# A change to a kernel

A Trainium2 kernel in raw Bass. Each change is traced through the code before it is run; then its result is given, and at the end why.

## The inputs

From the reference program:

~~~python
kernel_name = 'mk_flamingo_gated_d4_seqx_r4_73cd3e'
~~~

The reference program's inputs, by name, type and shape:

~~~text
x: float32 [16, 128, 256]
ctx_1024: float32 [16, 128, 256]
mask_BxSxS2_ik1: int32 [16, 128, 128]
g_xattn: float32 [4]
g_ffn: float32 [4]
L0_ffn_norm1_w: float32 [256]
L0_ffn_Wq: float32 [256, 256]
L0_ffn_Wk: float32 [256, 64]
L0_ffn_Wv: float32 [256, 64]
L0_ffn_Wo: float32 [256, 256]
L0_ffn_norm2_w: float32 [256]
L0_ffn_router_w: float32 [256, 8]
L0_ffn_router_b: float32 [8]
L0_ffn_W1: float32 [8, 256, 1024]
L0_ffn_b1: float32 [8, 1024]
L0_ffn_W2: float32 [8, 256, 1024]
L0_ffn_b2: float32 [8, 1024]
L0_ffn_W3: float32 [8, 1024, 256]
L0_ffn_b3: float32 [8, 256]
L1_xattn_Wq: float32 [256, 256]
L1_xattn_bq: float32 [256]
L1_xattn_Wk: float32 [256, 256]
L1_xattn_bk: float32 [256]
L1_xattn_Wv: float32 [256, 256]
L1_xattn_bv: float32 [256]
L1_xattn_Wo: float32 [256, 256]
L1_xattn_bo: float32 [256]
L1_ffn_sg_w: float32 [512, 256]
L1_ffn_su_w: float32 [512, 256]
L1_ffn_sd_w: float32 [256, 512]
L1_ffn_router_w: float32 [8, 256]
L1_ffn_routing_bias: float32 [8]
L1_ffn_wg: float32 [8, 512, 256]
L1_ffn_wu: float32 [8, 512, 256]
L1_ffn_wd: float32 [8, 256, 512]
L2_xattn_w_sim: float32 [768]
L2_xattn_b_sim: float32 [1]
L2_xattn_W_qv: float32 [1024, 256]
L2_xattn_b_qv: float32 [256]
L2_ffn_clip_x: float32 [1]
L2_ffn_clip_down: float32 [1]
L2_ffn_w_gate: float32 [704, 256]
L2_ffn_w_up: float32 [704, 256]
L2_ffn_w_down: float32 [256, 704]
L3_xattn_gamma: float32 [256]
L3_xattn_beta: float32 [256]
L3_ffn_Wg: float32 [4, 256]
L3_ffn_bg: float32 [4]
L3_ffn_Wi: float32 [1024, 256]
L3_ffn_Wo: float32 [256, 1024]
L3_ffn_A: float32 [4, 4, 256]
L3_ffn_B: float32 [4, 1024, 4]
~~~

## The kernel

This version passes the check below. Parts that the changes do not touch are left out, as marked.

~~~python
from contextlib import ExitStack
import numpy as np
import concourse.bass as bass
from concourse import mybir
ALU = mybir.AluOpType
ACT = mybir.ActivationFunctionType
AX = mybir.AxisListType.X
F32 = mybir.dt.float32
BF16 = mybir.dt.bfloat16
I32 = mybir.dt.int32
U32 = mybir.dt.uint32
B, S, D = 16, 128, 256
P = 128
KD = D // P
T = B * S
NH, DH = 16, 16
# ... lines 17 to 30 left out
def shape_constants():
# ... lines 32 to 44 left out
    c[:, C_HEAD:C_HEAD + 8] = (t[:, None] // DH) == np.arange(8)[None, :]
# ... lines 46 to 55 left out
def build(nc, I, out, first, last):
# ... lines 57 to 59 left out
    def sb_in(ctx, name, shape, dt=F32):
        return ctx.enter_context(nc.sbuf_tensor(name, shape, dt))
# ... lines 62 to 71 left out
    with top:
        X = sb_in(top, "X", [P, B, D])
# ... lines 74 to 84 left out
        PS = top.enter_context(nc.psum_tensor("PS", [P, NB, BANK], F32))
# ... lines 86 to 113 left out
        def layernorm(tag, rms=False, src=None):
# ... lines 115 to 117 left out
            with nc.Block() as block:
                @block.vector
                def _(dve):
# ... lines 121 to 129 left out
                    c.step(nc.vector.reciprocal(RSTD[:, :], SMALL[:, 1, :]))
# ... lines 131 to 133 left out
                    if rms:
# ... lines 135 to 141 left out
                        nc.vector.reciprocal(SMALL[:, 3, :], SMALL[:, 1, :]).then_inc(s_ok, 1)
# ... lines 143 to 184 left out
                        act.wait_ge(s_tr, i + 1)
                        nc.scalar.copy(target(i), bank(i, src.dtype)).then_inc(s_odd, 1)
        def stream(tag, jobs, matmuls, on_dve, on_act, before=None):
            s_full, s_even, s_odd = sem(f"{tag}_full"), sem(f"{tag}_emptied_dve"), sem(f"{tag}_emptied_act")
            with nc.Block() as block:
                @block.tensor
                def _(pe):
                    if before is not None:
                        before(pe)
                    for j in range(jobs):
                        if j >= NB:
                            pe.wait_ge(s_odd if j % 2 else s_even, (j - NB) // 2 + 1)
                        matmuls(j, PS[:, j % NB, :]).then_inc(s_full, 1)
                @block.vector
                def _(dve):
                    if before is not None:
                        before(dve)
                    for j in range(0, jobs, 2):
                        dve.wait_ge(s_full, j + 1)
                        on_dve(j, PS[:, j % NB, :]).then_inc(s_even, 1)
                @block.scalar
                def _(act):
                    if before is not None:
                        before(act)
                    for j in range(1, jobs, 2):
                        act.wait_ge(s_full, j + 1)
                        on_act(j, PS[:, j % NB, :]).then_inc(s_odd, 1)
        def project_cols(tag, W, srcT, dst, bias=None, scale=1.0, before=None, chunks=KD):
            blocks = T // BANK
            def mm(j, bank):
                c, n = divmod(j, blocks)
                for k in range(KD):
                    ins = nc.tensor.matmul(bank, W[:, k, c * P:(c + 1) * P], srcT[:, k, n * BANK:(n + 1) * BANK],
                                           start=(k == 0), stop=(k == KD - 1))
                return ins
            def target(j):
                c, n = divmod(j, blocks)
                return dst[:, c, n * BANK:(n + 1) * BANK]
            def on_dve(j, bank):
                c = j // blocks
                if bias is None:
                    return nc.vector.tensor_copy(target(j), bank)
                return nc.vector.tensor_scalar(target(j), bank, bias[:, c:c + 1], None, ALU.add)
            def on_act(j, bank):
                c = j // blocks
                if bias is None:
                    return nc.scalar.copy(target(j), bank)
                return nc.scalar.activation(target(j), bank, ACT.Identity, bias=bias[:, c:c + 1])
            stream(tag, chunks * blocks, mm, on_dve, on_act, before)
        def decay_layer():
            with ExitStack() as c:
                SQ = sb_in(c, "l0x_SQ", [P, B, D])
                R = sb_in(c, "l0x_R", [P, B, D])
                s_sq, s_r, s_t, s_x = sem("l0x_sq"), sem("l0x_r"), sem("l0x_t"), sem("l0x_x")
                with nc.Block() as block:
                    @block.scalar
                    def _(act):
                        for j in range(B // 2):
                            nc.scalar.activation(SQ[:, 2 * j:2 * j + 2, :], CTX[:, 2 * j:2 * j + 2, :],
                                                 ACT.Square).then_inc(s_sq, 1)
                    @block.tensor
                    def _(pe):
                        for j in range(B // 2):
                            pe.wait_ge(s_sq, j + 1)
                            nc.tensor.matmul(PS[:, j, :], CONST[:, C_DECAY:C_DECAY + P], SQ[:, 2 * j:2 * j + 2, :],
                                             start=True, stop=True).then_inc(s_r, 1)
                    @block.vector
                    def _(dve):
                        for j in range(B // 2):
                            two = slice(2 * j, 2 * j + 2)
                            dve.wait_ge(s_r, j + 1)
                            nc.vector.tensor_tensor(R[:, two, :], PS[:, j, :].rearrange("p (b d) -> p b d", b=2),
                                                    Z[:, two, :], ALU.mult).then_inc(s_t, 1)
                            dve.wait_ge(s_t, j + 1)
                            nc.vector.scalar_tensor_tensor(out=X[:, two, :], in0=R[:, two, :],
                                                           scalar=GATES[:, 0:1], in1=X[:, two, :],
                                                           op0=ALU.mult, op1=ALU.add).then_inc(s_x, 1)
        def attention_core(tag, QT, KT, V, AO, groups, causal):
            with ExitStack() as c:
                QR = sb_in(c, f"{tag}_QR", [P, 4, P])
# ... lines 265 to 271 stand in the diff
                (s_cm, s_kbd, s_s, s_max, s_shift, s_exp, s_turn, s_pt, s_pv, s_rd, s_ao, s_q) = (
                    sem(f"{tag}_{n}") for n in names_)
                SC = lambda u: PS[:, u % 4, :]
                TP = lambda u: PS[:, 4 + u % 2, :]
                O = lambda b: PS[:, 6 + b % 2, 0:NH * 17].rearrange("p (h e) -> p h e", e=17)
                UNITS = 4 * B
                STEP = 8
                def turns(eng, body):
                    for j in range(STEP):
                        body(0, j)
                    with eng.Fori(1, UNITS // STEP) as i:
                        for j in range(STEP):
                            body(i, j)
                begun = lambda i, j, n: not isinstance(i, int) or STEP * i + j >= n
                with nc.Block() as block:
                    @block.gpsimd
                    def _(pool):
                        def unit(i, j):
                            if j % 2:
                                return
                            chunk, ring, slot = (j // 2) % 2, (j // 2) % 4, (j // 2) % 4
                            tok = (2 * i + j // 4) * S
                            if begun(i, j, 8):
                                pool.wait_ge(s_s, 8 * i + j - 6)
                            nc.gpsimd.tensor_copy(QR[:, ring, :], QT[:, chunk, bass.ds(tok, S)]).then_inc(s_q, 1)
                            nc.gpsimd.tensor_tensor(
                                KBD[:, slot, :, :],
                                KT[:, chunk, bass.ds(tok, S)].rearrange("p (o s) -> p o s", o=1)
                                .broadcast_to([P, 8, S]),
                                CONST[:, C_HEAD:C_HEAD + 8].rearrange("p (h o) -> p h o", o=1)
                                .broadcast_to([P, 8, S]),
                                ALU.mult).then_inc(s_kbd, 1)
                        turns(pool, unit)
                    @block.tensor
                    def _(pe):
                        if causal:
                            pe.wait_ge(s_cm, 1)
                        def scores(i, j):
                            u = 8 * i + j
                            if j % 2 == 0:
                                pe.wait_ge(s_q, 4 * i + j // 2 + 1)
                                pe.wait_ge(s_kbd, 4 * i + j // 2 + 1)
                            if begun(i, j, 4):
                                pe.wait_ge(s_shift, u - 3)
                            if causal:
                                nc.tensor.matmul(SC(j), IDB[:, :], CM[:, :, :], start=True, stop=False)
                            nc.tensor.matmul(SC(j), QR[:, (j // 2) % 4, :],
                                             KBD[:, (j // 2) % 4, 4 * (j % 2):4 * (j % 2) + 4, :],
                                             start=not causal, stop=True).then_inc(s_s, 1)
                        def turn(i, j):
                            u = 8 * i + j
                            pe.wait_ge(s_exp, u + 1)
                            if begun(i, j, 2):
                                pe.wait_ge(s_pt, u - 1)
                            for h in range(4):
                                ins = nc.tensor.transpose(TP(j)[:, h * P:(h + 1) * P],
                                                          E[:, j % 4, h * P:(h + 1) * P], IDENT)
                            ins.then_inc(s_turn, 1)
                        def values(i, j):
                            quarter, b = j % 4, 2 * i + j // 4
                            pe.wait_ge(s_pt, 8 * i + j + 1)
                            if quarter == 0 and begun(i, j, 8):
                                pe.wait_ge(s_ao, b - 1)
                            for h in range(4):
                                g = (4 * quarter + h) * groups // NH
                                ins = nc.tensor.matmul(O(j // 4)[:, 4 * quarter + h, :],
                                                       PT[:, j % 2, h * P:(h + 1) * P], V[:, b, g, :],
                                                       start=(quarter == 0 and h == 0),
                                                       stop=(quarter == 3 and h == 3), skip_group_check=True)
                            ins.then_inc(s_pv, 1)
                        def unit(i, j):
                            scores(i, j)
                            if begun(i, j, 2):
                                turn(i, j - 2)
                            if begun(i, j, 3):
                                values(i, j - 3)
                        turns(pe, unit)
                        turn(UNITS // STEP, -2)
                        values(UNITS // STEP, -3)
                        turn(UNITS // STEP, -1)
                        values(UNITS // STEP, -2)
                        values(UNITS // STEP, -1)
                    @block.vector
                    def _(dve):
                        if causal:
# ... lines 357 to 387 stand in the diff
                        def copy(i, j):
                            act.wait_ge(s_turn, 8 * i + j + 1)
                            if begun(i, j, 2):
                                act.wait_ge(s_pv, 8 * i + j - 1)
                            nc.scalar.copy(PT[:, j % 2, :], TP(j)).then_inc(s_pt, 1)
                        def unit(i, j):
                            act.wait_ge(s_shift, 8 * i + j + 1)
                            nc.scalar.activation(E[:, j % 4, :], E[:, j % 4, :], ACT.Exp,
                                                 scale=DH ** -0.5).then_inc(s_exp, 1)
                            if begun(i, j, 2):
                                copy(i, j - 2)
                        turns(act, unit)
                        copy(UNITS // STEP, -2)
                        copy(UNITS // STEP, -1)
        def l0_attention():
            layernorm("l0a_ln", rms=True)
            with ExitStack() as c:
                AO = sb_in(c, "l0a_AO", [P, B, D])
                with ExitStack() as c2:
                    V = sb_in(c2, "l0a_V", [P, B, NG, DH + 1])
                    QT = sb_in(c2, "l0a_QT", [P, KD, T])
                    KT = sb_in(c2, "l0a_KT", [P, KD, T])
                    with ExitStack() as c3:
                        W = sb_in(c3, "l0a_W", [P, KD, 2 * D + NG * DH])
                        XR = AO
                        with ExitStack() as c4:
                            ZS = sb_in(c4, "l0a_ZS", [P, B, D])
                            TMP = sb_in(c4, "l0a_TMP", [P, 2, B, P])
                            N1 = sb_in(c4, "l0a_N1", [P, D])
                            CS = sb_in(c4, "l0a_CS", [P, 4, P])
                            s_w, s_n, s_cs, s_zs, s_p, s_q, s_xr = (
                                sem(f"l0a_{n}") for n in ("w", "norm_w", "tables", "zs", "prod", "prod_pool", "xr"))
                            with nc.Block() as block:
                                @block.sync
                                def _(sp):
                                    sp.dma_start(N1[:, :], I["norm1_rows"]).then_inc(s_n, 16)
                                    at = 0
                                    for w, n in (("L0_ffn_Wq", D), ("wk_rep", D), ("L0_ffn_Wv", NG * DH)):
                                        sp.dma_start(W[:, :, at:at + n],
                                                     I[w].rearrange("(k p) n -> p k n", p=P)).then_inc(s_w, 16)
                                        at += n
                                    sp.wait_ge(s_w, 48)
                                @block.vector
                                def _(dve):
                                    dve.wait_ge(s_n, 16)
                                    we = N1[:, :].rearrange("p (i two) -> p two i", two=2)
                                    for n, (tab, par) in enumerate(((C_COS, 0), (C_SIN, 1), (C_SIN, 0), (C_COS, 1))):
                                        nc.vector.tensor_tensor(CS[:, n, :], CONST[:, tab:tab + P], we[:, par, :],
                                                                ALU.mult).then_inc(s_cs, 1)
                                    for b in range(0, B, 2):
                                        nc.vector.tensor_scalar(ZS[:, b, :], Z[:, b, :], SMALL[:, 3, b:b + 1], None,
                                                                ALU.mult).then_inc(s_zs, 1)
                                    dve.wait_ge(s_cs, 4)
                                    dve.wait_ge(s_zs, B)
                                    v = ZS[:, :, :].rearrange("p b (i two) -> p b two i", two=2)
                                    tab = lambda n: CS[:, n, :].rearrange("p (o i) -> p o i", o=1).broadcast_to([P, B, P])
                                    nc.vector.tensor_tensor(XR[:, :, 0:P], v[:, :, 0, :], tab(0), ALU.mult).then_inc(s_p, 1)
                                    nc.vector.tensor_tensor(XR[:, :, P:D], v[:, :, 0, :], tab(2), ALU.mult).then_inc(s_p, 1)
                                    nc.vector.tensor_tensor(TMP[:, 1, :, :], v[:, :, 1, :], tab(3), ALU.mult).then_inc(s_p, 1)
                                    dve.wait_ge(s_p, 3)
                                    nc.vector.tensor_tensor(XR[:, :, P:D], XR[:, :, P:D], TMP[:, 1, :, :],
                                                            ALU.add).then_inc(s_xr, 1)
                                    dve.wait_ge(s_q, 1)
                                    nc.vector.tensor_tensor(XR[:, :, 0:P], XR[:, :, 0:P], TMP[:, 0, :, :],
                                                            ALU.subtract).then_inc(s_xr, 1)
                                @block.scalar
                                def _(act):
                                    for b in range(1, B, 2):
                                        nc.scalar.mul(ZS[:, b, :], Z[:, b, :], SMALL[:, 3, b:b + 1]).then_inc(s_zs, 1)
                                @block.gpsimd
                                def _(pool):
                                    pool.wait_ge(s_zs, B)
                                    pool.wait_ge(s_cs, 4)
                                    v = ZS[:, :, :].rearrange("p b (i two) -> p b two i", two=2)
                                    nc.gpsimd.tensor_tensor(
                                        TMP[:, 0, :, :], v[:, :, 1, :],
                                        CS[:, 1, :].rearrange("p (o i) -> p o i", o=1).broadcast_to([P, B, P]),
                                        ALU.mult).then_inc(s_q, 1)
                        transpose_all("l0a_xr", XR, ZT)
                        project_cols("l0a_q", W[:, :, 0:D], ZT, QT)
# ... lines 468 to 502 left out
        def project_values(tag, W, srcT, V, heads, bias=None):
            s_one = sem(f"{tag}_one")
            with nc.Block() as block:
                @block.gpsimd
                def _(pool):
                    nc.gpsimd.memset(V[:, :, :, DH], 1.0).then_inc(s_one, 1)
            def empty(j, bank):
                src = bank[:, 0:heads * DH].rearrange("p (h e) -> p h e", e=DH)
                if bias is None:
                    return nc.vector.tensor_copy(V[:, j, :, 0:DH], src)
                return nc.vector.tensor_tensor(V[:, j, :, 0:DH], src,
                                               bias.rearrange("p (h e) -> p h e", e=DH), ALU.add)
            rows_out(tag, W, srcT, empty)
        def l1_attention():
            layernorm("l1a_ln")
            transpose_all("l1a_z", Z, ZT)
            with ExitStack() as c:
# ... lines 520 to 533 left out
                with ExitStack() as c2:
                    V = sb_in(c2, "l1a_V", [P, B, NH, DH + 1])
# ... lines 536 to 560 left out
        def top_two(s_chain_name, c, dve, SRC, M8, IX, IXF, OH, experts):
# ... lines 562 to 569 left out
            iota = CONST[:, C_IOTA:C_IOTA + experts].rearrange("p (o e) -> p o e", o=1).broadcast_to([P, B, experts])
            for k in range(2):
                c.step(nc.vector.tensor_tensor(
                    OH[:, k, :, :], iota,
                    IXF[:, :, k:k + 1].broadcast_to([P, B, experts]), ALU.is_equal))
            c.wait()
        def route(tag, RW, bias_rows, gating, W12, SLOT, TE, expert_tiles):
            E8 = 8
            with ExitStack() as c:
# ... lines 579 to 597 left out
                sums = PS[:, 2, 0:B * E8].rearrange("p (b e) -> p b e", e=E8)
                with nc.Block() as block:
                    @block.tensor
                    def _(pe):
# ... lines 602 to 609 left out
                        nc.tensor.matmul(sums, ONES[:, :], A[:, :, :], start=True, stop=True).then_inc(s_rank, 1)
# ... lines 611 to 623 left out
                    def _(dve):
                        c = Chain(dve, s_dve)
                        dve.wait_ge(s_log, 1)
                        ins = nc.vector.tensor_tensor(
                            L[:, :, :], logits,
                            bias_rows.rearrange("p (o e) -> p o e", o=1).broadcast_to([P, B, E8]), ALU.add)
# ... lines 630 to 632 left out
                        else:
# ... lines 634 to 637 left out
                            c.step(nc.vector.reciprocal(L[:, :, :], L[:, :, :]))
# ... lines 639 to 642 left out
                        if gating == "softmax":
# ... lines 644 to 647 left out
                            c.step(nc.vector.reciprocal(W12[:, 0, :], G[:, 1, :]))
                            c.wait()
                            c.step(nc.vector.tensor_tensor(W12[:, 1, :], W12[:, 0, :], G[:, 0, :], ALU.mult))
                        else:
                            c.step(nc.vector.tensor_tensor(G[:, 1, :], M8[:, :, 1], M8[:, :, 0], ALU.add))
                            c.wait()
                            c.step(nc.vector.reciprocal(G[:, 2, :], G[:, 1, :]))
# ... lines 655 to 658 left out
                        c.step(nc.vector.tensor_copy(SUMS[:, 0, :, :], sums))
# ... lines 660 to 683 left out
                        c.step(nc.vector.tensor_tensor(SUMS[:, 1 - at, :, :], SUMS[:, at, :, :], sums, ALU.subtract))
# ... lines 685 to 687 left out
                        c.step(nc.vector.tensor_tensor(
                            CMP[:, :, :],
                            ST[:, first_tile, 1:E8].rearrange("p (o e) -> p o e", o=1).broadcast_to([P, expert_tiles, E8 - 1]),
                            IOTA_T[:, :].rearrange("p (t o) -> p t o", o=1).broadcast_to([P, expert_tiles, E8 - 1]),
                            ALU.is_le))
                        c.wait()
                        c.step(nc.vector.tensor_reduce(TEF[:, :], CMP[:, :, :], AX, ALU.add))
                        c.step(nc.vector.tensor_tensor(
                            SUMS[:, at, :, :], SUMS[:, 1 - at, :, :],
                            ST[:, 0, :].rearrange("p (o e) -> p o e", o=1).broadcast_to([P, B, E8]), ALU.add))
# ... lines 698 to 702 left out
                        for k in range(2):
                            c.step(nc.vector.tensor_reduce(G[:, k, :], SL[:, k, :, :], AX, ALU.add))
# ... lines 705 to 728 left out
        def expert_tiles(tag, tiles, FF, WUP, WDOWN, TE, bias):
            NF = FF // P
            R = SLOTS // P
            with ExitStack() as c:
# ... lines 733 to 761 left out
                begun = lambda i, j, n: not isinstance(i, int) or 2 * i + j >= n
                with nc.Block() as block:
                    @block.sync
                    def _(sp):
                        def load(i, j):
                            t = 2 * i + j
                            e = sp.value_load(TE[0:1, bass.ds(t, 1)], min_val=0, max_val=WUP.shape[0] - 1)
                            if begun(i, j, 2):
# ... lines 770 to 772 left out
                            if bias:
                                if begun(i, j, 2):
# ... lines 775 to 777 left out
                            if begun(i, j, 2):
# ... lines 779 to 786 left out
                    def _(pool):
                        def rows(i, j):
                            t = 2 * i + j
                            if begun(i, j, 2):
# ... lines 791 to 793 left out
                            if begun(i, j, 2):
# ... lines 795 to 807 left out
                    def _(pe):
                        def turn(i, j):
                            t = 2 * i + j
                            pe.wait_ge(s_row[j % 2], 16 * (i + j // 2 + 1))
                            if begun(i, j, 2):
# ... lines 813 to 818 left out
                        def up(i, j):
# ... lines 820 to 822 left out
                            for f in range(NF):
                                if begun(i, j, 1) or f >= 4:
# ... lines 825 to 832 left out
                        def down(i, j):
# ... lines 834 to 836 left out
                            if begun(i, j, 2):
# ... lines 838 to 844 left out
                        def tile(i, j):
                            up(i, j)
                            turn(i, j + 1)
                            if begun(i, j, 1):
# ... lines 849 to 853 left out
                    def _(act):
                        def tile(i, j):
                            t = 2 * i + j
                            for f in range(NF):
                                act.wait_ge(s_h, NF * t + f + 1)
                                if begun(i, j, 1) or f >= 4:
# ... lines 860 to 871 left out
                    def _(dve):
                        def tile(i, j):
                            t = 2 * i + j
                            if begun(i, j, 2):
# ... lines 876 to 886 left out
                            if begun(i, j, 1):
                                out_rows(i, j - 1)
                        def out_rows(i, j):
                            t = 2 * i + j
                            dve.wait_ge(s_y, t + 1)
                            if begun(i, j, 2):
                                dve.wait_ge(s_store[j % 2], 16 * (i + j // 2))
                            src = yb(j).rearrange("p (r d) -> p r d", r=R)
                            if bias:
                                ins = nc.vector.tensor_tensor(
                                    Y[:, j % 2, :, :], src,
                                    BD[:, j % 2, :].rearrange("p (o d) -> p o d", o=1).broadcast_to([P, R, D]), ALU.add)
# ... lines 899 to 948 left out
        def l0_moe():
            with ExitStack() as c:
# ... lines 951 to 953 left out
                with ExitStack() as c2:
# ... lines 955 to 962 left out
                    with nc.Block() as block:
# ... lines 964 to 973 left out
                        def _(dve):
# ... lines 975 to 978 left out
                            nc.vector.reciprocal(SMALL[:, 3, :], SMALL[:, 2, :]).then_inc(s_st, 1)
# ... lines 980 to 1010 left out
        def clear_rows():
            ZERO = sb_in(top, "ZERO", [P, D])
            s_z0, s_zero = sem("zero_made"), sem("xs_cleared")
            with nc.Block() as block:
# ... lines 1015 to 1018 left out
                def _(sp):
                    sp.wait_ge(s_z0, 1)
                    n = XS.shape[0] // P
                    sp.dma_start(XS.rearrange("(n p) d -> p n d", p=P),
                                 ZERO[:, :].rearrange("p (o d) -> p o d", o=1).broadcast_to([P, n, D])).then_inc(s_zero, 16)
                    sp.wait_ge(s_zero, 16)
        def rows_softmax(tag, QT, extra_col, E, NMAX, mask=None, scale=1.0):
            with ExitStack() as c:
                RS = sb_in(c, f"{tag}_RS", [P, 2, B])
                LG = sb_in(c, f"{tag}_LG", [P, 4, S]) if mask else None
                s_s, s_max, s_exp, s_u, s_rec, s_e, s_m = (
                    sem(f"{tag}_{n}") for n in ("scores", "max", "exp", "extra", "recip", "softmax", "masked"))
                W = S + (1 if extra_col else 0)
                with nc.Block() as block:
                    @block.tensor
                    def _(pe):
                        for b in range(B):
# ... lines 1036 to 1045 left out
                            ins.then_inc(s_s, 1)
                    @block.vector
                    def _(dve):
                        for b in range(B):
                            dve.wait_ge(s_s, b + 1)
# ... lines 1051 to 1063 left out
                            nc.vector.tensor_reduce(NMAX[:, b:b + 1], logits, AX, ALU.max,
                                                    negate=True).then_inc(s_max, 1)
                        dve.wait_ge(s_exp, B)
                        nc.vector.reciprocal(RS[:, 1, :], RS[:, 0, :]).then_inc(s_rec, 1)
                        dve.wait_ge(s_rec, 1)
                        nc.vector.tensor_tensor(
                            E[:, :, :], E[:, :, :],
                            RS[:, 1, :].rearrange("p (b o) -> p b o", o=1).broadcast_to([P, B, S]),
                            ALU.mult).then_inc(s_e, 1)
                    @block.scalar
                    def _(act):
                        for b in range(B):
                            act.wait_ge(s_max, b + 1)
# ... lines 1077 to 1098 left out
        def l2_attention():
            layernorm("l2a_ln")
            transpose_all("l2a_z", Z, ZT)
            with ExitStack() as c:
# ... lines 1103 to 1111 left out
                NM = sb_in(c, "l2a_NM", [P, B])
# ... lines 1113 to 1131 left out
                rows_softmax("l2a_s", ZW, (WC[:, 0, :].rearrange("p (k o) -> p k o", o=1), U), E, NM)
# ... lines 1133 to 1158 left out
                with nc.Block() as block:
                    @block.vector
                    def _(dve):
                        ch = Chain(dve, s_st)
                        ch.step(nc.vector.tensor_tensor(MF[:, 0, :], U[:, :], NM[:, :], ALU.subtract))
# ... lines 1164 to 1166 left out
                        ch.step(nc.vector.tensor_reduce(BR[:, 0:1], PS[0:B, 0, 0:S], AX, ALU.max, negate=True))
                        dve.wait_ge(s_ex, 1)
                        ch.step(nc.vector.reciprocal(BR[:, 2:3], BR[:, 1:2]))
# ... lines 1170 to 1203 left out
                with nc.Block() as block:
# ... lines 1205 to 1214 left out
                    def _(dve):
                        nc.vector.tensor_scalar(BQ[:, :], BQ[:, :], GATES[:, 2:3], None, ALU.mult).then_inc(s_gb, 1)
                        dve.wait_ge(s_gb, 1)
                        nc.vector.tensor_tensor(X[:, :, :], X[:, :, :],
                                                BQ[:, :].rearrange("p (o d) -> p o d", o=1).broadcast_to([P, B, D]),
# ... lines 1220 to 1246 left out
        def global_scale(tag, PM, OUT, clip):
            s_ar, s_st = sem(f"{tag}_largest"), sem(f"{tag}_steps")
            with nc.Block() as block:
# ... lines 1250 to 1253 left out
                def _(dve):
# ... lines 1255 to 1259 left out
                    ch.step(nc.vector.reciprocal(OUT[:, 1:2], OUT[:, 3:4]))
        def l2_ffn():
# ... lines 1262 to 1265 left out
            with ExitStack() as c:
# ... lines 1267 to 1279 left out
                with ExitStack() as c2:
# ... lines 1281 to 1288 left out
                    with nc.Block() as block:
# ... lines 1290 to 1297 left out
                        def _(dve):
                            ch = Chain(dve, sem("l2f_steps"))
                            NW = 2 * NC6
                            ch.step(nc.vector.tensor_reduce(PM[:, 0:1], Z[:, :, :].rearrange("p b d -> p (b d)"),
                                                            AX, ALU.max, apply_absolute_value=True))
                            ch.step(nc.vector.tensor_reduce(WS[:, 1, 0:NW], WR[:, :, :], AX, ALU.max,
                                                            apply_absolute_value=True))
                            ch.step(nc.vector.tensor_reduce(WS[:, 1, NW:], WD[:, :, :], AX, ALU.max,
# ... lines 1306 to 1309 left out
                            ch.step(nc.vector.reciprocal(WS[:, 1, :], WS[:, 0, :]))
# ... lines 1311 to 1313 left out
                            ch.step(nc.vector.reciprocal(CL[:, :], CL[:, :]))
# ... lines 1315 to 1334 left out
                    with nc.Block() as block:
# ... lines 1336 to 1355 left out
                        def _(dve):
                            nc.vector.tensor_tensor(
                                DG, CONST[:, C_IDENT:C_IDENT + P].rearrange("p (o d) -> p o d", o=1).broadcast_to([P, KD, P]),
                                WS[:, 0, 2 * NC6:].rearrange("p (k o) -> p k o", o=1).broadcast_to([P, KD, P]),
# ... lines 1360 to 1380 left out
                s_g, s_s, s_h, s_m, s_0 = (sem(f"l2f_{n}") for n in ("up", "silu", "hidden", "largest", "cleared"))
                units = [(n, ch) for n in range(T // BANK) for ch in range(NC6)]
                with nc.Block() as block:
# ... lines 1384 to 1396 left out
                    def _(act):
                        for u, (n, ch) in enumerate(units):
# ... lines 1399 to 1402 left out
                            nc.scalar.activation(SG[0:m, u % 2, :], PS[0:m, 2 * (u % 4), :], ACT.Silu,
                                                 scale=FS[0:m, ch:ch + 1]).then_inc(s_s, 1)
                    def largest(u, dve):
                        n, ch = units[u]
                        m = rows_of(ch)
                        dve.wait_ge(s_h, u + 1)
                        nc.vector.tensor_reduce(HM[0:m, u:u + 1], H[0:m, ch, n * BANK:(n + 1) * BANK], AX, ALU.max,
                                                apply_absolute_value=True).then_inc(s_m, 1)
                    @block.vector
                    def _(dve):
                        nc.vector.memset(HM[:, :], 0.0).then_inc(s_0, 1)
                        dve.wait_ge(s_0, 1)
                        for u, (n, ch) in enumerate(units):
                            m = rows_of(ch)
                            dve.wait_ge(s_s, u + 1)
# ... lines 1418 to 1422 left out
                            if u >= 1:
                                largest(u - 1, dve)
                        largest(len(units) - 1, dve)
                        dve.wait_ge(s_m, len(units))
                        nc.vector.tensor_reduce(PM[:, 1:2], HM[:, :], AX, ALU.max).then_inc(s_0, 1)
# ... lines 1428 to 1460 left out
        def l3_attention():
            layernorm("l3a_ln")
            transpose_all("l3a_z", Z, ZT)
            with ExitStack() as c:
# ... lines 1465 to 1469 left out
                NM = sb_in(c, "l3a_NM", [P, B])
# ... lines 1471 to 1484 left out
                rows_softmax("l3a_s", ZT, None, E, NM, mask=(M01, NEG), scale=D ** -0.5)
# ... lines 1486 to 1503 left out
                def finish(eng, api, s, lo, hi):
                    span = slice(lo, hi)
                    row = lambda n: GB[:, n, :].rearrange("p (o d) -> p o d", o=1).broadcast_to([P, hi - lo, D])
# ... lines 1507 to 1517 left out
        def l3_ffn():
# ... lines 1519 to 1522 left out
            with ExitStack() as c:
# ... lines 1524 to 1534 left out
                with ExitStack() as c2:
                    LG = sb_in(c2, "l3f_LG", [P, B, E4])
                    SC = sb_in(c2, "l3f_SC", [P, B, 8])
# ... lines 1538 to 1550 left out
                    with nc.Block() as block:
                        @block.gpsimd
                        def _(pool):
                            nc.gpsimd.memset(ONES[:, :], 1.0).then_inc(s_one, 1)
                            nc.gpsimd.memset(SC[:, :, :], -1.0).then_inc(s_one, 1)
# ... lines 1556 to 1593 left out
                        def _(dve):
                            ch = Chain(dve, s_st)
                            col = lambda v, n: v.rearrange("p (b o) -> p b o", o=1).broadcast_to([P, B, n])
                            dve.wait_ge(s_l, 1)
                            ch.step(nc.vector.tensor_tensor(
                                LG[:, :, :], lowbank[:, :, 0:E4],
                                BG[:, :].rearrange("p (o e) -> p o e", o=1).broadcast_to([P, B, E4]), ALU.add))
                            ch.wait()
                            ch.step(nc.vector.tensor_reduce(MX[:, 0, :], LG[:, :, :], AX, ALU.max))
# ... lines 1603 to 1606 left out
                            ch.step(nc.vector.tensor_reduce(MX[:, 1, :], LG[:, :, :], AX, ALU.add))
                            ch.wait()
                            ch.step(nc.vector.reciprocal(MX[:, 2, :], MX[:, 1, :]))
                            ch.wait()
                            dve.wait_ge(s_one, 2)
                            ch.step(nc.vector.tensor_tensor(SC[:, :, 0:E4], LG[:, :, :], col(MX[:, 2, :], E4), ALU.mult))
                            ch.wait()
                            top_two("l3f", ch, dve, SC, M8, IX, IXF, OH, E4)
                            for k in range(2):
                                ch.step(nc.vector.tensor_tensor(
                                    LO[:, k, :, :].rearrange("p b (e r) -> p b e r", e=E4),
                                    lowbank[:, :, E4:].rearrange("p b (e r) -> p b e r", e=E4),
                                    OH[:, k, :, :].rearrange("p b (e o) -> p b e o", o=1).broadcast_to([P, B, E4, RK]),
# ... lines 1620 to 1623 left out
                            for n in range(8):
                                if n >= 2:
                                    dve.wait_ge(s_wb, n - 1)
                                nc.vector.tensor_tensor(
                                    DG[:, n % 2, :, :],
                                    IDENT.rearrange("p (o s) -> p o s", o=1).broadcast_to([P, 4, P]),
                                    M8[:, 4 * (n % 4):4 * (n % 4) + 4, n // 4:n // 4 + 1].broadcast_to([P, 4, P]),
# ... lines 1631 to 1733 left out
def kernel(**inputs):
# ... lines 1735 to 1739 left out
    rows = lambda v: _np.ascontiguousarray(_np.broadcast_to(v.reshape(1, -1), (P, v.size)))
    cols = lambda v: v.reshape(-1, P).T
    arrays = {
# ... lines 1743 to 1750 left out
        "wk_rep": _np.repeat(a["L0_ffn_Wk"].reshape(D, NG, 1, DH), NH // NG, axis=2).reshape(D, D),
# ... lines 1752 to 1769 left out
    arrays["l0_b3_rows"] = _np.broadcast_to(a["L0_ffn_b3"][:, None, :], (8, P, D))
# ... lines 1771 to 1802 left out
~~~

## The check

Each version is built for the chip and then run in the instruction-level simulator with its race detector on. The run must end, and the outputs must be finite and agree with the reference within bounds. A version can fail by a data race, a semaphore race, a deadlock, NaN or inf, wrong values, a read of memory that it has not written, or a refusal by the build. The simulator fills memory that was never written with NaN and refuses most reads of bytes that still belong to an earlier tile.

## Change 1, to the kernel above

~~~diff
--- before.py
+++ after.py
@@ -265,7 +265,7 @@
                 KBD = sb_in(c, f"{tag}_KBD", [P, 4, 8, P])
                 E = sb_in(c, f"{tag}_E", [P, 4, BANK])
                 PT = sb_in(c, f"{tag}_PT", [P, 2, BANK])
-                NM = sb_in(c, f"{tag}_NM", [P, 2, 4])
+                NM = sb_in(c, f"{tag}_NM", [P, 4, 4])
                 RD = sb_in(c, f"{tag}_RD", [P, 2, NH])
                 CM = sb_in(c, f"{tag}_CM", [P, 4, P], BF16)
                 names_ = ("cm", "kbd", "s", "max", "shifted", "exp", "turned", "pt", "pv", "rd", "ao", "q")
@@ -357,31 +357,42 @@
                             nc.vector.tensor_copy(
                                 CM[:, :, :], CONST[:, C_CAUSAL:C_CAUSAL + P].rearrange("p (o s) -> p o s", o=1)
                                 .broadcast_to([P, 4, P])).then_inc(s_cm, 1)
+                        def sums(i, n):
+                            dve.wait_ge(s_pv, 8 * i + 4 * n + 4)
+                            nc.vector.reciprocal(RD[:, n % 2, :], O(n)[:, :, DH]).then_inc(s_rd, 1)
                         def norm(i, n):
                             b = 2 * i + n
-                            dve.wait_ge(s_pv, 8 * i + 4 * n + 4)
-                            nc.vector.reciprocal(RD[:, n % 2, :], O(n)[:, :, DH]).then_inc(s_rd, 1)
                             dve.wait_ge(s_rd, b + 1)
                             nc.vector.tensor_tensor(
                                 AO[:, b, :].rearrange("p (h e) -> p h e", e=DH), O(n)[:, :, 0:DH],
                                 RD[:, n % 2, :].rearrange("p (h o) -> p h o", o=1).broadcast_to([P, NH, DH]),
                                 ALU.mult).then_inc(s_ao, 1)
-                        def unit(i, j):
+                        def largest(i, j):
+                            dve.wait_ge(s_s, 8 * i + j + 1)
+                            nc.vector.tensor_reduce(NM[:, j % 4, :], SC(j).rearrange("p (h s) -> p h s", h=4),
+                                                    AX, ALU.max, negate=True).then_inc(s_max, 1)
+                        def shift(i, j):
                             u = 8 * i + j
-                            dve.wait_ge(s_s, u + 1)
-                            nc.vector.tensor_reduce(NM[:, j % 2, :], SC(j).rearrange("p (h s) -> p h s", h=4),
-                                                    AX, ALU.max, negate=True).then_inc(s_max, 1)
                             dve.wait_ge(s_max, u + 1)
                             if begun(i, j, 4):
                                 dve.wait_ge(s_turn, u - 3)
                             nc.vector.tensor_tensor(
                                 E[:, j % 4, :].rearrange("p (h s) -> p h s", h=4),
                                 SC(j).rearrange("p (h s) -> p h s", h=4),
-                                NM[:, j % 2, :].rearrange("p (h o) -> p h o", o=1).broadcast_to([P, 4, P]),
+                                NM[:, j % 4, :].rearrange("p (h o) -> p h o", o=1).broadcast_to([P, 4, P]),
                                 ALU.add).then_inc(s_shift, 1)
+                        def unit(i, j):
+                            largest(i, j)
+                            if begun(i, j, 1):
+                                shift(i, j - 1)
                             if j % 4 == 3 and begun(i, j, 4):
-                                norm(i, j // 4 - 1)
+                                sums(i, j // 4 - 1)
+                            if j % 4 == 0 and begun(i, j, 8):
+                                norm(i, j // 4 - 2)
                         turns(dve, unit)
+                        shift(UNITS // STEP, -1)
+                        norm(UNITS // STEP, -2)
+                        sums(UNITS // STEP, -1)
                         norm(UNITS // STEP, -1)
                     @block.scalar
                     def _(act):
~~~

### Trace

**Step 1. The hunks in order.**
- Hunk 1: `NM` grows from `[P, 2, 4]` to `[P, 4, 4]`, which is 32 more bytes per partition.
- Hunk 2a: `norm` loses its `s_pv` wait and its reciprocal. They become `sums(i, n)`, touching `RD`, O banks 6 and 7, `s_pv` and `s_rd`.
- Hunk 2b: the old DVE `unit` splits into `largest` (SC banks 0 to 3, `NM[j % 4]`, `s_s`, `s_max`) and `shift` (`E`, `NM[j % 4]`, `s_max`, `s_turn`, `s_shift`).
- Hunk 2c: the new `unit` runs `largest(u)`, `shift(u-1)`, then `sums` at `j % 4 == 3` and `norm` at `j % 4 == 0`.
- Hunk 2d: the tail is `shift(8,-1)`, `norm(8,-2)`, `sums(8,-1)`, `norm(8,-1)`.

**Step 2. Index arithmetic of `shift`.** At i=0, j=0 `begun(0,0,1)` is false, so nothing is shifted. At j=1 `shift(0,0)` gives u=0. At i=1, j=0 `shift(1,-1)` gives u=7; `-1 % 4` is 3, so E slot 3, NM slot 3 and SC bank 3, and 7%4 is also 3. Its `begun` is true because i is a register, giving `s_turn >= 4`. In the prologue the guard first fires at u=4, with `s_turn >= 1`. The tail call `shift(8,-1)` is u=63, waiting `s_max >= 64` and `s_turn >= 60`. The loop's last shift is 62, so 0 through 63 each occur once, in order.

**Step 3. Is NM overwritten before it is read?** `largest(u)` writes the slot that `shift(u-4)` read. DVE issue order alone is not enough. The chain is `dve.wait_ge(s_s, 8 * i + j + 1)`, met by scores(u), which PE issued after `pe.wait_ge(s_shift, u - 3)`, meaning shift(u-4) completed. For u=8: scores(8) needs `s_shift >= 5`, hence shift(4) is done, and slot 0 is free. Only `largest(u)` writes `NM` between largest(u-1) and shift(u-1), and slots u and u-1 differ. The RAW side is `dve.wait_ge(s_max, u + 1)`. largest(u+1) may also have incremented, but both increments come from the FIFO DVE queue, so the value u+1 cannot come without largest(u). The VectorE page of the Trainium skill warns that the drain does not protect a same-engine read after write; this semaphore does.

**Step 4. Is an SC bank overwritten while `largest` or `shift` still reads it?** scores(u+4) writes the bank of u and waits for `s_shift >= u+1`. That is shift(u), the last reader. largest(u) completed before shift(u) started, through `s_max`. The later shift therefore only delays PE. Banks 4 and 5 are PE and ACT, while DVE reads 0 to 3 and 6 to 7, so the bank x quadrant rule of the skill's PSUM page has no new pair.

**Step 5. E.** shift(u) writes slot u%4, last used by unit u-4. `dve.wait_ge(s_turn, u - 3)` means turn(u-4) finished reading it, and turn(u-4) itself followed exp(u-4). ACT's exp(u) waits `s_shift >= u+1`, so it reads a written slot.

**Step 6. Which batches do `sums` and `norm` treat?** `sums`: i=0, j=3 is excluded (3 < 4); i=0, j=7 is `sums(0,0)`, batch 0, `s_pv >= 4`; i=1, j=3 is `sums(1,-1)`, batch 1, `s_pv >= 8`; i=7, j=7 is batch 14, `s_pv >= 60`. The tail `sums(8,-1)` is batch 15, `s_pv >= 64`. `norm`: i=0 has j=0 and j=4 excluded; i=1, j=0 is `norm(1,-2)`, b=0, `s_rd >= 1`; i=1, j=4 is `norm(1,-1)`, b=1, `s_rd >= 2`; i=7, j=4 is b=13. The tail gives 14, then 15. Every batch appears once. Parity agrees: n=-2 gives bank 6 and RD slot 0 for even b; n=-1 gives bank 7 and slot 1. The register index 2*i-2 runs from 0 to 12, in bounds of AO.

**Step 7. Does `norm` miss the removed `s_pv` wait?** It reads O(b) after `s_rd >= b+1`. The order on DVE is sums(b) at unit 4b+7, norm(b) at 4b+8, sums(b+1) at 4b+11, so the count b+1 is sums(b)'s own increment. sums(b) followed `s_pv >= 4b+4`, all four quarters, and matmuls complete in order. The operands are covered by that chain.

**Step 8. Reuse of the O bank and RD, now held longer.** values of batch b, quarter 0, wait `s_ao >= b-1`, which is norm(b-2) finished. For b=2 that is `s_ao >= 1`, norm(0). The first write to bank 6 follows the last read of it. sums(b) writes the RD slot of norm(b-2), and sums(b) waits on `s_pv` increments after that same `s_ao` wait, so the RD write is ordered too.

**Step 9. Can the later order deadlock?** PE unit u runs scores(u), turn(u-2), values(u-3).
- scores(u) needs shift(u-4), from DVE unit u-3.
- turn(u-2) needs exp(u-2), thus shift(u-2), from DVE unit u-1, which needs only scores(u-1).
- values(u-3) needs copy(u-3), which sits behind exp(u-1) on ACT, thus shift(u-1) in DVE unit u. That unit first runs largest(u), which needs scores(u), already issued at the head of PE unit u. This is the tightest edge, and it closes. shift(u-1) also wants turn(u-5), from PE unit u-3.

sums at DVE unit w=4b+7 needs values(w-4), issued in PE unit w-1; its copy waits behind exp(w-2), whose shift is in DVE unit w-1. No dependence on DVE unit w or later. For b=14: w=63, values(59), PE unit 62.

PE's `s_ao` wait for batch b is at PE unit 4b+3; norm(b-2) is at DVE unit 4b, behind only shift(4b-1) and largest(4b). For b=15: values(60) in PE unit 63 needs norm(13), DVE unit 60.

**Step 10. The tail.** After the loop, DVE runs shift(63), which needs turn(59), PE unit 61. ACT then runs exp(63) and copy(61), followed by copy(62) and copy(63); PE runs turn(62), values(61), turn(63), values(62) and values(63), bringing `s_pv` to 64. norm(14) needs `s_rd >= 15`, already issued at unit 63. sums(15) waits for 64, and norm(15) for `s_rd >= 16`. No later `s_ao` wait depends on it. Everything ends.

**Step 11. Operands and space.** The instructions are the old ones with new slots: the reduce reads PSUM, while `shift` and `norm` each have one PSUM tensor input and one SBUF. All start at partition 0, so the different-quadrant hazard on the VectorE page has no case. The SBUF total cannot be formed from the printed lines, and 32 bytes is small growth.

**Step 12. Weighing.** No fault was found. The riskiest new access is `largest(u)` writing `NM[:, j % 4, :]` before shift(u-1); it is closed by `pe.wait_ge(s_shift, u - 3)` through `s_s`. The closest progress edge, values(u-3) on shift(u-1), closes because scores(u) precedes it on PE. The forecast is a pass; the residual risk is the unseen space total.

Verdict before the run: it passes the check (chance of passing: 95 in 100).

### Result

The version passed the check.

## Why change 1 passed

A near version deadlocked:

~~~text
DeadlockException: Deadlock detected!
simulate(): machine quiescent with 30 timeline(s) still parked — deadlock:
  Core 0: PE waits for ACT, ACT waits for DVE, DVE waits for PE.
  The program has branches, so an instruction said to be still to come may never run.
  Core 0: PE is stuck at I-887 (Matmult, kernel.py:337): l0a_pt (Sem131) is 3 and must be >= 4. ACT I-1316 (TensorCopy, kernel.py:40
~~~

From that version to this one:

~~~diff
--- before.py
+++ after.py
@@ -386,10 +386,11 @@
                             if begun(i, j, 1):
                                 shift(i, j - 1)
-                            if j % 4 == 1 and begun(i, j, 5):
+                            if j % 4 == 3 and begun(i, j, 4):
                                 sums(i, j // 4 - 1)
-                            if j % 4 == 2 and begun(i, j, 5):
-                                norm(i, j // 4 - 1)
+                            if j % 4 == 0 and begun(i, j, 8):
+                                norm(i, j // 4 - 2)
                         turns(dve, unit)
                         shift(UNITS // STEP, -1)
+                        norm(UNITS // STEP, -2)
                         sums(UNITS // STEP, -1)
                         norm(UNITS // STEP, -1)
~~~

The place most likely to break is `sums`. Its `dve.wait_ge(s_pv, 8 * i + 4 * n + 4)` stalls the DVE queue, which must also issue the shifts that let PE and ACT advance.

For batch 0 it needs values(3). That needs copy(3), which ACT issues only after exp(5), and exp(5) waits for shift(5). DVE issues shift(5) in its unit 6, because `shift(i, j - 1)` lags by one unit. The line `if j % 4 == 3 and begun(i, j, 4):` puts `sums` in unit 7, after shift(6), so every DVE instruction it depends on is already issued.

The near version used `if j % 4 == 1 and begun(i, j, 5):`, which is unit 5, after shift(4). DVE then waits on values(3), PE waits in values(3) for copy(3), and ACT waits for shift(5), which lies behind the blocked wait. The message shows this ring: PE waits for ACT, ACT for DVE, DVE for PE, and `l0a_pt` is 3 and must be at least 4, which is the `s_pt` wait of values(3).

The deciding rule, from the code: a wait must not need work that its own queue issues later.

The trace in hindsight. The forecast was right. Step 9 decided it: "No dependence on DVE unit w or later" for w=4b+7 recounts correctly. At w=7, values(3) is in PE unit 6, and its copy follows exp(5), whose shift is in DVE unit 6. The near version's unit 5 fails this same test.

One clause of step 9 is too strong: of shift(u-2) in DVE unit u-1 it says "which needs only scores(u-1)", but that shift also waits on `s_turn` for turn(u-6). PE issues turn(u-6) in its unit u-4, so the conclusion stands. Steps 2, 6 and 10, with the batch, slot and tail counts, hold on recount. Step 11 left the SBUF total open because the lines are left out; the result settles that the build accepts it. The run also reported no race over `NM`, `RD` or the O banks; it settles nothing about the chip.

To carry over. When a software-pipelined engine loop delays one stage and places a blocking wait between stages, expand that wait through the other engines' queues to the last instruction it needs from its own queue, and check that this was issued earlier.
